# A change to a kernel

A Trainium2 kernel in raw Bass. Each change is traced through the code before it is run; then its result is given, and at the end why.

## The inputs

From the reference program:

~~~python
kernel_name = 'mk_xattn_ffn_d1_seqx_r8_2f834d'
~~~

The reference program's inputs, by name, type and shape:

~~~text
x: float32 [32, 128, 128]
ctx_1024: float32 [32, 128, 128]
L0_xattn_wq_w: float32 [16, 128, 8]
L0_xattn_wq_b: float32 [16, 8]
L0_xattn_wk_w: float32 [16, 128, 8]
L0_xattn_wk_b: float32 [16, 8]
L0_xattn_wv_w: float32 [16, 128, 8]
L0_xattn_wv_b: float32 [16, 8]
L0_xattn_wo_w: float32 [128, 128]
L0_xattn_wo_b: float32 [128]
L0_ffn_norm_w: float32 [128]
L0_ffn_w1: float32 [512, 128]
L0_ffn_w3: float32 [512, 128]
L0_ffn_w2: float32 [128, 512]
L0_ffn_gate_w: float32 [8, 128]
L0_ffn_a1: float32 [8, 16, 128]
L0_ffn_b1: float32 [8, 512, 16]
L0_ffn_a3: float32 [8, 16, 128]
L0_ffn_b3: float32 [8, 512, 16]
L0_ffn_a2: float32 [8, 16, 512]
L0_ffn_b2: float32 [8, 128, 16]
~~~

## The kernel

This version passes the check below. Parts that the changes do not touch are left out, as marked.

~~~python
from contextlib import ExitStack
import concourse.bass as bass
from concourse import mybir
F32 = mybir.dt.float32
F32R = mybir.dt.float32r
BF16 = mybir.dt.bfloat16
U32 = mybir.dt.uint32
ALU = mybir.AluOpType
ACT = mybir.ActivationFunctionType
AX_X = mybir.AxisListType.X
BATCH, SEQ, D = 32, 128, 128
HEADS, DK = 16, 8
FF, EXPERTS, RANK, TOP = 512, 8, 16, 2
ER = EXPERTS * RANK
P = 128
TILES = 4
BLK = TILES * SEQ
BLOCKS = BATCH // TILES
CHUNKS = FF // P
LN_EPS, RMS_EPS = 1e-5, 1e-6
LORA_SCALE = 32.0 / 16.0
STEPS = [(0, 0), (1, 0), (0, 1), (1, 1), (2, 0), (3, 0), (2, 1), (3, 1)]
NSTEPS = len(STEPS)
SECOND = [STEPS.index((c, 1)) for c in range(CHUNKS)]
SILU_RING = 4
A2_ORDER = ((1, 2, 0, 3), (0, 2, 3, 1))
W2_ORDER = (1, 2, 3, 0)
FIRST_A2_ORDER = ((0, 1, 2, 3), (0, 2, 1, 3))
FIRST_W2_ORDER = (1, 0, 2, 3)
LAST_A2_ORDER = ((0, 1, 2, 3), (1, 0, 2, 3))
LAST_W2_ORDER = (1, 0, 3, 2)
WARM = 32
AHEAD = 2
INDICES = TOP * TILES
CHOICE = INDICES // 2 + TILES
WKV, A13, W13, B13, W2A2, B2 = range(6)
TERMS = ((0, 0), (0, 1), (1, 0))
class Signal:
    def __init__(self, sem, per_block, first):
        self.sem, self.per_block = sem, per_block
        self.first = per_block if first is None else first
    def of(self, block, n=None):
        if block == 0:
            return self.first if n is None else n
        return self.first + (block - 1) * self.per_block + (self.per_block if n is None else n)
WHOLE, HALVES = None, (0, 1)
def tiles(i):
    return range(TILES) if i is WHOLE else range(2 * i, 2 * i + 2)
def span(i):
    return slice(0, TILES) if i is WHOLE else slice(2 * i, 2 * i + 2)
def cols(i):
    return slice(0, BLK) if i is WHOLE else slice(i * BLK // 2, (i + 1) * BLK // 2)
def groups(i):
    return slice(0, TILES * HEADS) if i is WHOLE else slice(i * 2 * HEADS, (i + 1) * 2 * HEADS)
def upto(i):
    return None if i is WHOLE else i + 1
def build_program(nc: bass.Bass, x, ctx_t, wkv, query_w, mask_w, attn_w, rows, hidden_w, lora_w, down_w, b2, row_expert, out):
    with ExitStack() as ctx:
        def sb(name, shape, dt=F32):
            return ctx.enter_context(nc.sbuf_tensor(name, shape, dt))
        def psum(name):
            return ctx.enter_context(nc.psum_tensor(name, [P, BLK], F32))
        def sem(name):
            return ctx.enter_context(nc.semaphore(name))
        def signal(name, per_block=1, first=None):
            return Signal(sem(name), per_block, first)
# ... lines 67 to 89 left out
        w2a2 = [sb("w2a2_hi", [P, CHUNKS, D + ER], F32R), sb("w2a2_lo", [P, CHUNKS, D + ER], F32R)]
# ... lines 91 to 142 left out
        act_second = sb("act_second", [P, CHUNKS, BLK])
        w13_raw, b13_raw = act_second[:, 0:2, :], act_second[:, 2:4, :]
        scaled = sb("scaled", [P, 2, BLK])
        b_split = [sb("b_hi", [P, CHUNKS, BLK], F32R), sb("b_lo", [P, CHUNKS, BLK], F32R)]
        z_split = [sb("z_hi", [P, CHUNKS, BLK], F32R), sb("z_lo", [P, CHUNKS, BLK], F32R)]
        v_parts = sb("v_parts", [P, 2, BLK])
# ... lines 149 to 155 left out
        h1_ps = [psum("h1_ps0"), psum("h1_ps1")]
        h3_ps = [psum("h3_ps0"), psum("h3_ps1")]
        z_ps, b_ps = psum("z_ps"), psum("b_ps")
        even_ps, odd_ps = psum("even_ps"), psum("odd_ps")
        pair_a, pair_b = (even_ps, odd_ps), (z_ps, b_ps)
        def xn_t_bank(n, i):
            return pair_a[i] if n == 0 else h1_ps[0] if n < AHEAD else z_ps
        def kv_bank(n, half):
            return h3_ps[half] if n < AHEAD else (b_ps, z_ps)[half]
        def q_bank(n, i):
            return pair_a[i] if n == 0 else h1_ps[1] if n < AHEAD else odd_ps
        def ktv_bank(n, i):
            return pair_b[i] if n == 0 else h1_ps[0] if n < AHEAD else z_ps
        def o_bank(n, i):
            return pair_b[i] if n == 0 else h1_ps[1] if n < AHEAD else b_ps
        def heads_bank(n, i):
            return pair_a[i] if n == 0 else even_ps
        def wo_bank(n, i):
            return pair_b[i] if n == 0 else even_ps
        def tok_bank(n, i):
            return pair_a[i] if n == 0 else odd_ps
        def logits_bank(n, i):
            return pair_b[i] if n == 0 else even_ps
        def u_bank(n, s):
            return (odd_ps, even_ps)[s] if n == 0 else h3_ps[s]
        y_bank, out_bank = even_ps, odd_ps
        last_out, last_turned = (odd_ps, h1_ps[0]), (even_ps, h3_ps[0])
        choice_dram = nc.dram_tensor("choice_dram", (2, P * CHOICE), F32).ap()
        wkv_in = sem("wkv_in")
        query_w_in = sem("query_w_in")
        mask_in = sem("mask_in")
        attn_w_in = sem("attn_w_in")
        rows_in = sem("rows_in")
        hidden_w_in = sem("hidden_w_in")
        lora_w_in = sem("lora_w_in")
        down_w_in = sem("down_w_in")
        b2_in = sem("b2_in")
        x_first = [sem("x_first0"), sem("x_first1")]
        ctx_first = [sem("ctx_first0"), sem("ctx_first1")]
# ... lines 195 to 241 left out
        t_hi_done = signal("t_hi_done", first=2)
        t_lo_done = signal("t_lo_done", first=2)
# ... lines 244 to 269 left out
        silu_done = signal("silu_done", NSTEPS)
        act_done = signal("act_done", NSTEPS)
# ... lines 272 to 276 left out
        b_hi_done = signal("b_hi_done", CHUNKS - 1)
# ... lines 278 to 280 left out
        z_lo_pair = signal("z_lo_pair")
        z_lo_done = signal("z_lo_done", 2)
        a2z_mm = signal("a2z_mm")
        a2b_mm = signal("a2b_mm")
        v_part_done = signal("v_part_done", 2)
        v_done = signal("v_done")
        v_hi_done = signal("v_hi_done")
        v_lo_done = signal("v_lo_done")
        o_t_mm = signal("o_t_mm")
        o_t_done = signal("o_t_done")
        y_mm = signal("y_mm")
        y_done = signal("y_done")
        stored = signal("stored", 16)
        last_v_part = [sem("last_v_part0"), sem("last_v_part1")]
        last_v = sem("last_v")
        last_v_hi = sem("last_v_hi")
        last_v_lo = sem("last_v_lo")
        last_o_t_mm = sem("last_o_t_mm")
        last_o_t = sem("last_o_t")
        last_y_mm = sem("last_y_mm")
        last_y = sem("last_y")
        last_stored = sem("last_stored")
        def chosen_index(k):
            words = chosen[:].bitcast(BF16).rearrange("q (p c) -> q c p", c=2 * CHOICE)
            return words[:, k * TILES:(k + 1) * TILES, :]
        def chosen_gap():
            return chosen[:].rearrange("q (p c) -> q c p", c=CHOICE)[:, INDICES // 2:, :]
        def tile4(ap):
            return ap[:].rearrange("p (t d) -> p t d", t=TILES)
        def flat(ap):
            return ap[:].rearrange("p t d -> p (t d)")
        def as_f32(ap):
            return ap.bitcast(F32)
        PARTS = (slice(0, 2), slice(2, 3), slice(3, 4))
        LAST = BLOCKS - 1
        HALF = BLK // 2
        def half(i):
            return slice(i * HALF, (i + 1) * HALF)
        block = ctx.enter_context(nc.Block())
        @block.sync
        def _(sp):
            def load_x(n):
                if n >= 2:
                    sp.wait_ge(x1_done.sem, x1_done.of(n - 2))
                sp.dma_start(flat(x_in[n % 2]), x[:, n * BLK:(n + 1) * BLK]).then_inc(x_loaded[n % 2].sem, 16)
            def load_ctx(n):
                if n - 1 < AHEAD:
                    sp.wait_ge(kv_mm.sem, kv_mm.of(n - 1))
                else:
                    sp.wait_ge(ctx_lo_done.sem, ctx_lo_done.of(n - 1 - AHEAD))
                sp.dma_start(ctx_in[:], ctx_t[:, n * BLK:(n + 1) * BLK]).then_inc(ctx_loaded.sem, 16)
# ... lines 332 to 340 left out
            def store(n):
                sp.wait_ge(y_done.sem, y_done.of(n))
                sp.dma_start(out[:, n * BLK:(n + 1) * BLK], flat(y)).then_inc(stored.sem, 16)
# ... lines 344 to 373 left out
        def _(pe):
            def turn(dst, src, i=WHOLE):
                for t in tiles(i):
                    mm = nc.tensor.transpose(dst[:, t * P:(t + 1) * P], src(t), ident)
                return mm
            def by_tile(dst, stationary, moving, n=P, i=WHOLE):
                for t in tiles(i):
                    mm = nc.tensor.matmul(dst[:, t * n:(t + 1) * n], stationary(t), moving(t), start=True, stop=True)
                return mm
# ... lines 383 to 422 left out
            def spread_rows():
                pe.wait_ge(rows_in, 16)
                pe.wait_ge(ones_ready, 1)
                nc.tensor.matmul(h1_ps[1][:, 0:3 * P + EXPERTS], ones[:], row_in[:], start=True, stop=True)\
                    .then_inc(rows_mm, 1)
# ... lines 428 to 437 left out
            def keys_times_values(n, i=WHOLE):
                pe.wait_ge(kv_done.sem, kv_done.of(n, upto(i)))
                if n == 1:
                    pe.wait_ge(xn_t_done.sem, xn_t_done.of(1))
                by_tile(ktv_bank(n, i), lambda t: kv[:, t, 0:P], lambda t: kv[:, t, P:2 * P], i=i)\
                    .then_inc(ktv_mm.sem, 1)
            def attention_out(n, i=WHOLE):
                pe.wait_ge(q_t_done.sem, q_t_done.of(n, upto(i)))
                pe.wait_ge(ktv_done.sem, ktv_done.of(n, upto(i)))
                by_tile(o_bank(n, i), lambda t: q_t[:, t * P:(t + 1) * P], lambda t: ktv[:, t, :], i=i)\
                    .then_inc(o_mm.sem, 1)
            def turn_heads(n, i=WHOLE):
                pe.wait_ge(heads_done.sem, heads_done.of(n, upto(i)))
                if n == 1:
                    pe.wait_ge(umf_done.sem, umf_done.of(0))
                elif n > 1:
                    pe.wait_ge(logits_done.sem, logits_done.of(n - 1))
                turn(heads_bank(n, i), lambda t: heads[:, t, :], i).then_inc(heads_t_mm.sem, 1)
            def project(n, i=WHOLE):
                if n == 0:
                    pe.wait_ge(wo_ready, 1)
                pe.wait_ge(heads_t_done.sem, heads_t_done.of(n, upto(i)))
                by_tile(wo_bank(n, i), lambda t: heads_t[:, t * P:(t + 1) * P], lambda t: wo_sb[:], i=i)\
                    .then_inc(wo_mm.sem, 1)
# ... lines 462 to 490 left out
            def first_ratio():
                pe.wait_ge(masks_done.sem, masks_done.of(0, 1))
                pe.wait_ge(e_gap_done.sem, e_gap_done.of(0))
                turn(z_ps, lambda t: e_gap[:, t:t + 1].to_broadcast([P, P])).then_inc(ratio_mm.sem, 1)
# ... lines 495 to 506 left out
            def hidden_bank_free(b, n, s):
# ... lines 508 to 517 left out
                else:
                    pe.wait_ge(silu_done.sem, silu_done.of(b - 1, 7 + n))
            def hidden_base(b, n, s):
                c = STEPS[n][0]
                for i, (w, m) in enumerate(TERMS):
                    nc.tensor.matmul((h1_ps, h3_ps)[s][n % 2][:], w13[w][:, s, c * P:(c + 1) * P],
                                     t_split[b % 2][m][:], start=(i == 0), stop=False, skip_group_check=True)
            def hidden_lora(b, n, s):
# ... lines 526 to 530 left out
                for i, (w, m) in enumerate(((0, 0), (1, 0), (0, 1))):
# ... lines 532 to 535 left out
                    mm = nc.tensor.matmul((h1_ps, h3_ps)[s][n % 2][:], b13[w][:, s, c * P:(c + 1) * P],
                                          um[k][m][:, s, :], start=False, stop=(i == 2), skip_group_check=True)
                mm.then_inc((h1_mm, h3_mm)[s].sem, 1)
            def first_base(n, s):
                pe.wait_ge(w_lo_ready[W13], 1)
                pe.wait_ge(t_hi_done.sem, t_hi_done.of(0))
                pe.wait_ge(t_lo_done.sem, t_lo_done.of(0))
                hidden_bank_free(0, n, s)
                hidden_base(0, n, s)
            def hidden(b, n, halves=(0, 1)):
                if b == 0 and n == 0:
                    pe.wait_ge(w_lo_ready[B13], 1)
                for s in halves:
                    if b > 0 or n >= 2:
                        hidden_bank_free(b, n, s)
                        if STEPS[n][1] == 0:
                            hidden_base(b, n, s)
                    hidden_lora(b, n, s)
            def a2_product(b, c, k):
                order = (FIRST_A2_ORDER if b == 0 else LAST_A2_ORDER if b == LAST else A2_ORDER)[k]
                first, last = order[0], order[-1]
                if c == first:
                    if b == 0:
                        pe.wait_ge(w_lo_ready[W2A2], 1)
                    if b + 2 < BLOCKS:
                        used = (ktv_done, o_shifted)[k]
                        pe.wait_ge(used.sem, used.of(b + 2))
                    else:
                        pe.wait_ge(v_part_done.sem, v_part_done.of(b - 1, k + 1))
                bank, split, lo_pair, lo_done, done = ((z_ps, z_split, z_lo_pair, z_lo_done, a2z_mm),
                                                       (b_ps, b_split, b_lo_pair, b_lo_done, a2b_mm))[k]
                if c < 2:
                    pe.wait_ge(lo_pair.sem, lo_pair.of(b))
                else:
                    pe.wait_ge(lo_done.sem, lo_done.of(b, c - 1))
                for i, (w, m) in enumerate(TERMS):
                    mm = nc.tensor.matmul(bank[:], w2a2[w][:, c, D:D + ER], split[m][:, c, :],
                                          start=(c == first and i == 0), stop=(c == last and i == 2),
                                          skip_group_check=True)
                if c == last:
                    mm.then_inc(done.sem, 1)
            def w2_product(b, c):
                if c < 2:
                    pe.wait_ge(z_lo_pair.sem, z_lo_pair.of(b))
                else:
                    pe.wait_ge(z_lo_done.sem, z_lo_done.of(b, c - 1))
                first = (FIRST_W2_ORDER if b == 0 else LAST_W2_ORDER if b == LAST else W2_ORDER)[0]
                if c == first:
                    if b + 1 < BLOCKS:
                        pe.wait_ge(t_hi_done.sem, t_hi_done.of(b + 1))
                        pe.wait_ge(t_lo_done.sem, t_lo_done.of(b + 1))
                    else:
                        pe.wait_ge(o_t_done.sem, o_t_done.of(b - 1))
                        pe.wait_ge(silu_done.sem, silu_done.of(b))
                        pe.wait_ge(act_done.sem, act_done.of(b))
                for i, (w, m) in enumerate(TERMS):
                    if b < LAST:
                        nc.tensor.matmul(out_bank[:], w2a2[w][:, c, 0:D], z_split[m][:, c, :],
                                         start=(c == first and i == 0), stop=False, skip_group_check=True)
                        continue
                    for h in range(2):
                        nc.tensor.matmul(last_out[h][:, 0:HALF], w2a2[w][:, c, 0:D], z_split[m][:, c, half(h)],
                                         start=(c == first and i == 0), stop=False, skip_group_check=True)
            def b2_product(b):
                if b == 0:
                    pe.wait_ge(w_lo_ready[B2], 1)
                pe.wait_ge(v_hi_done.sem, v_hi_done.of(b))
                pe.wait_ge(v_lo_done.sem, v_lo_done.of(b))
                for i, (w, m) in enumerate(TERMS):
                    mm = nc.tensor.matmul(out_bank[:], b2_split[w][:], v_split[m][:], start=False, stop=(i == 2),
                                          skip_group_check=True)
                mm.then_inc(o_t_mm.sem, 1)
            def tail(b):
                pe.wait_ge(o_t_done.sem, o_t_done.of(b))
                if b + 2 < BLOCKS:
                    pe.wait_ge(x1_done.sem, x1_done.of(b + 2))
                elif b + 1 < BLOCKS:
                    pe.wait_ge(logits_done.sem, logits_done.of(b + 1))
                else:
                    pe.wait_ge(y_done.sem, y_done.of(b - 1))
                turn(y_bank, lambda t: o_t[:, t * P:(t + 1) * P]).then_inc(y_mm.sem, 1)
            def last_b2(i):
                pe.wait_ge(last_v_hi, i + 1)
                pe.wait_ge(last_v_lo, i + 1)
                for j, (w, m) in enumerate(TERMS):
                    mm = nc.tensor.matmul(last_out[i][:, 0:HALF], b2_split[w][:], v_split[m][:, half(i)], start=False,
                                          stop=(j == 2), skip_group_check=True)
                mm.then_inc(last_o_t_mm, 1)
            def last_turn(i):
                pe.wait_ge(last_o_t, i + 1)
                pe.wait_ge(y_done.sem, y_done.of(LAST - 1))
                for t in (2 * i, 2 * i + 1):
                    mm = nc.tensor.transpose(last_turned[i][:, t * P:(t + 1) * P], o_t[:, t * P:(t + 1) * P], ident)
                mm.then_inc(last_y_mm, 1)
            pe.wait_ge(scrap_ready, 1)
            for _ in range(WARM):
# ... lines 632 to 742 left out
            hidden(LAST, 1)
            hidden(LAST, 2)
            hidden(LAST, 3)
            hidden(LAST, 4)
            b2_product(LAST - 1)
            hidden(LAST, 5, (0,))
            hidden(LAST, 5, (1,))
            hidden(LAST, 6)
            a2_product(LAST, 1, 1)
            hidden(LAST, 7)
            tail(LAST - 1)
            a2_product(LAST, 0, 1)
            w2_product(LAST, 1)
            a2_product(LAST, 2, 1)
            a2_product(LAST, 0, 0)
            a2_product(LAST, 3, 1)
            a2_product(LAST, 1, 0)
            a2_product(LAST, 2, 0)
            a2_product(LAST, 3, 0)
            w2_product(LAST, 0)
            w2_product(LAST, 3)
            w2_product(LAST, 2)
            last_b2(0)
            last_b2(1)
            last_turn(0)
            last_turn(1)
        @block.scalar
        def _(sc):
            def normalise(dst, src, scale, bias, done):
                for t in range(TILES):
                    op = nc.scalar.activation(dst[:, t, :], src[:, t, :], ACT.Identity, bias=bias[:, t:t + 1],
                                              scale=scale[:, t:t + 1])
                op.then_inc(done.sem, 1)
            def normal_x(n):
                sc.wait_ge(shift_done.sem, shift_done.of(n))
                if n == 1:
                    sc.wait_ge(xn_t_mm.sem, xn_t_mm.of(0))
                normalise(xn, x_in[n % 2], rstd, shift, xn_done)
            def rows_spread():
                sc.wait_ge(rows_mm, 1)
                nc.scalar.copy(rows_sb[:], h1_ps[1][:, 0:3 * P + EXPERTS]).then_inc(rows_ready, 1)
            def x_turned(n, i=WHOLE):
                sc.wait_ge(xn_t_mm.sem, xn_t_mm.of(n, upto(i)))
                nc.scalar.copy(xn_t[:, cols(i)], xn_t_bank(n, i)[:, cols(i)]).then_inc(xn_t_done.sem, 1)
            def ctx_high(n):
                sc.wait_ge(ctx_loaded.sem, ctx_loaded.of(n))
                sc.wait_ge(kv_mm.sem, kv_mm.of(n - 1))
                nc.scalar.copy(ctx_split[0][:], ctx_in[:]).then_inc(ctx_hi_done.sem, 1)
            def queries(n, i=WHOLE):
                if n == 0:
                    sc.wait_ge(query_w_in, 16)
                sc.wait_ge(q_mm.sem, q_mm.of(n, upto(i)))
                nc.scalar.activation(q_t[:, cols(i)], q_bank(n, i)[:, cols(i)], ACT.Identity, bias=bq_sb[:, 0:1])\
                    .then_inc(q_t_done.sem, 1)
            def exp_o(n, i=WHOLE):
                sc.wait_ge(o_shifted.sem, o_shifted.of(n, upto(i)))
                nc.scalar.activation(e_o[:, groups(i)], e_o[:, groups(i)], ACT.Exp).then_inc(o_exp.sem, 1)
            def heads_turned(n, i=WHOLE):
                sc.wait_ge(heads_t_mm.sem, heads_t_mm.of(n, upto(i)))
                nc.scalar.copy(heads_t[:, cols(i)], heads_bank(n, i)[:, cols(i)]).then_inc(heads_t_done.sem, 1)
            def normal_tok(n):
                sc.wait_ge(shift2_done.sem, shift2_done.of(n))
                normalise(tok, x1[n % 3], rstd2, shift2, tok_done)
            def tok_turned(n, i=WHOLE):
# ... lines 807 to 809 left out
                src = tok_bank(n, i)[:, cols(i)]
                nc.scalar.activation(tok_t[:, cols(i)], src, ACT.Identity, scale=nw_sb[:, 0:1]).then_inc(tok_t_done.sem, 1)
                nc.scalar.activation(t_split[n % 2][0][:, cols(i)], src, ACT.Identity, scale=nw_sb[:, 0:1])\
                    .then_inc(t_hi_done.sem, 1)
            def exp_gap(n):
                sc.wait_ge(gap_done.sem, gap_done.of(n))
                src = gap[:] if n == 0 else choice_gap
                nc.scalar.activation(e_gap[:], src, ACT.Exp).then_inc(e_gap_done.sem, 1)
            def first_spread(k, i):
                done = (onehot_done, onehot_diff)[k]
                sc.wait_ge(done.sem, done.of(0, upto(i)))
                src = onehot[:, 2 * k, span(i)].unsqueeze(3).to_broadcast([P, len(tiles(i)), EXPERTS, RANK])
                nc.scalar.copy(spread[:, k, span(i)], src).then_inc(spread_done.sem, 1)
            def first_masks(i):
                sc.wait_ge(masks_mm.sem, masks_mm.of(0, i + 1))
                nc.scalar.copy(masks[0][:, :, cols(i)], pair_b[i][:].rearrange("p (k c) -> p k c", k=TOP))\
                    .then_inc(masks_done.sem, 1)
            def weight_high(i, loaded, split, raw):
                sc.wait_ge(loaded, 16)
                nc.scalar.copy(split[0][:], raw).then_inc(w_hi_ready[i], 1)
            def silu_table():
                sc.wait_ge(const_pool, 1)
                nc.scalar.activation(table[:], minus_one[:, 0:1], ACT.Silu)
            def first_ratio():
                sc.wait_ge(ratio_mm.sem, ratio_mm.of(0))
                nc.scalar.copy(ratio[:], z_ps[:]).then_inc(ratio_done.sem, 1)
            def exp_ratio(n):
                sc.wait_ge(chosen_in.sem, chosen_in.of(n))
                sc.wait_ge(scaled_done.sem, scaled_done.of(n - 1))
                sc.wait_ge(scaled_last.sem, scaled_last.of(n - 1))
                sc.wait_ge(mask_scaled.sem, mask_scaled.of(n - 1))
                nc.scalar.activation(tile4(ratio), chosen_gap(), ACT.Exp).then_inc(ratio_done.sem, 1)
            def um_high(n, k):
                sc.wait_ge(umf_done.sem, umf_done.of(n, 2 * k + 2))
                nc.scalar.copy(um[k][0][:], umf[k][:]).then_inc(um_hi_done.sem, 1)
            def first_um_high(k, i):
                sc.wait_ge(umf_done.sem, umf_done.of(0, 4 * k + 2 * i + 2))
                nc.scalar.copy(um[k][0][:, :, cols(i)], umf[k][:, :, cols(i)]).then_inc(um_hi_done.sem, 1)
            def silu_step(b, n):
                sc.wait_ge(h1_mm.sem, h1_mm.of(b, n + 1))
                nc.scalar.activation(silu[:, n % SILU_RING, :], h1_ps[n % 2][:], ACT.Silu).then_inc(silu_done.sem, 1)
            def b_high(b, part):
                sc.wait_ge(act_done.sem, act_done.of(b, SECOND[part + 1] + 1))
                nc.scalar.copy(b_split[0][:, PARTS[part], :], act_second[:, PARTS[part], :]).then_inc(b_hi_done.sem, 1)
            def z_high(b, part):
                if part == 0:
                    sc.wait_ge(total_pair.sem, total_pair.of(b))
                else:
                    sc.wait_ge(total_done.sem, total_done.of(b, part))
                nc.scalar.copy(z_split[0][:, PARTS[part], :], act_first[:, PARTS[part], :]).then_inc(z_hi_done.sem, 1)
            def v_high(b):
                sc.wait_ge(v_done.sem, v_done.of(b))
                nc.scalar.copy(v_split[0][:], v[:]).then_inc(v_hi_done.sem, 1)
            def output_t(b):
                sc.wait_ge(o_t_mm.sem, o_t_mm.of(b))
                nc.scalar.copy(o_t[:], out_bank[:]).then_inc(o_t_done.sem, 1)
            def last_high(i):
                sc.wait_ge(last_v, i + 1)
                nc.scalar.copy(v_split[0][:, half(i)], v[:, half(i)]).then_inc(last_v_hi, 1)
            def last_output(i):
                sc.wait_ge(last_o_t_mm, i + 1)
                nc.scalar.copy(o_t[:, half(i)], last_out[i][:, 0:HALF]).then_inc(last_o_t, 1)
# ... lines 872 to 992 left out
        def _(ve):
# ... lines 994 to 1002 left out
            def first_normalise(dst, src, mean_var, rs, rstd_sig, done, i):
                ve.wait_ge(rstd_sig.sem, rstd_sig.of(0, upto(i)))
                for t in tiles(i):
                    op = nc.vector.tensor_scalar(dst[:, t, :], src[:, t, :], mean_var[:, t, 0:1], rs[:, t:t + 1],
                                                 ALU.subtract, ALU.mult)
                op.then_inc(done.sem, 1)
# ... lines 1009 to 1026 left out
            def mask_ktv(n, i=WHOLE):
                if n == 0:
                    ve.wait_ge(mask_in, 16)
                ve.wait_ge(ktv_mm.sem, ktv_mm.of(n, upto(i)))
                nc.vector.tensor_tensor(ktv[:, span(i)], tile4(ktv_bank(n, i))[:, span(i)],
                                        mask_sb.unsqueeze(1).to_broadcast([P, len(tiles(i)), P]), ALU.mult)\
                    .then_inc(ktv_done.sem, 1)
            def top_of_o(n, i=WHOLE):
                ve.wait_ge(o_mm.sem, o_mm.of(n, upto(i)))
                o = o_bank(n, i)[:].rearrange("p (g k) -> p g k", k=DK)[:, groups(i)]
                nc.vector.tensor_reduce(top_o[:, groups(i)], o, AX_X, ALU.max).then_inc(top_o_done.sem, 1)
# ... lines 1038 to 1045 left out
            def sum_exp(n, i=WHOLE):
                ve.wait_ge(o_exp.sem, o_exp.of(n, upto(i)))
                nc.vector.tensor_reduce(sum_o[:, groups(i)], e_o[:, groups(i)], AX_X, ALU.add).then_inc(sum_o_done.sem, 1)
                ve.wait_ge(sum_o_done.sem, sum_o_done.of(n, upto(i)))
                nc.vector.reciprocal(rec_o[:, groups(i)], sum_o[:, groups(i)]).then_inc(rec_o_done.sem, 1)
            def residual(n, i=WHOLE):
                ve.wait_ge(wo_mm.sem, wo_mm.of(n, upto(i)))
                nc.vector.tensor_tensor(x1[n % 3][:, span(i)], tile4(wo_bank(n, i))[:, span(i)],
                                        x_in[n % 2][:, span(i)], ALU.add).then_inc(x1_done.sem, 1)
            def moments_x1(n, i=WHOLE):
                ve.wait_ge(x1_done.sem, x1_done.of(n, upto(i)))
                if n == 1:
                    ve.wait_ge(var2_done.sem, var2_done.of(0))
                moments(x1[n % 3], stats2, mv2, stats2_done, mv2_done, n, i)
# ... lines 1060 to 1078 left out
            def first_gap():
                ve.wait_ge(top_l_done.sem, top_l_done.of(0))
                nc.vector.tensor_tensor(gap[:], top_l[:, :, 1], top_l[:, :, 0], ALU.subtract).then_inc(gap_done.sem, 1)
            def choose(n):
                ve.wait_ge(top_l_done.sem, top_l_done.of(n))
                for t in range(TILES):
                    op = nc.vector.max_index(top_i[:, t, :], top_l[:, t, :], logits[:, t, :])
                op.then_inc(top_i_done.sem, 1)
# ... lines 1087 to 1112 left out
            def first_weight(n):
                ve.wait_ge(e_gap_done.sem, e_gap_done.of(n))
                nc.vector.tensor_scalar(den[:], e_gap[:], 1.0, None, ALU.add).then_inc(den_done.sem, 1)
                ve.wait_ge(den_done.sem, den_done.of(n))
                nc.vector.reciprocal(w_first[n % 2][:], den[:]).then_inc(w_first_done.sem, 1)
            def first_mask_u(k, i):
                ve.wait_ge(masks_done.sem, masks_done.of(0, i + 1))
                ve.wait_ge(u_mm.sem, u_mm.of(0))
                for s in range(2):
                    nc.vector.scalar_tensor_tensor(out=umf[k][:, s, cols(i)], in0=u_bank(0, s)[:, cols(i)],
                                                   scalar=LORA_SCALE, in1=masks[0][:, k, cols(i)], op0=ALU.mult,
                                                   op1=ALU.mult).then_inc(umf_done.sem, 1)
            def first_um_low(i):
                ve.wait_ge(um_hi_done.sem, um_hi_done.of(0, i + 1))
                nc.vector.tensor_tensor(um[0][1][:, :, cols(i)], umf[0][:, :, cols(i)],
                                        as_f32(um[0][0][:, :, cols(i)]), ALU.subtract).then_inc(um_first_lo.sem, 1)
# ... lines 1129 to 1137 left out
            def um_low(n):
                ve.wait_ge(um_hi_done.sem, um_hi_done.of(n, 1))
                nc.vector.tensor_tensor(um[0][1][:], umf[0][:], as_f32(um[0][0][:]), ALU.subtract)\
                    .then_inc(um_first_lo.sem, 1)
            def act_step(b, n):
                c, k = STEPS[n]
                if b > 0 and k == 0 and c < 2:
                    ve.wait_ge(z_lo_pair.sem, z_lo_pair.of(b - 1))
                if b > 0 and k == 1 and c < 2:
                    ve.wait_ge(b_lo_pair.sem, b_lo_pair.of(b - 1))
                if b > 0 and k == 1 and c == 2:
                    ve.wait_ge(scaled_done.sem, scaled_done.of(b - 1))
                ve.wait_ge(silu_done.sem, silu_done.of(b, n + 1))
                ve.wait_ge(h3_mm.sem, h3_mm.of(b, n + 1))
                nc.vector.tensor_tensor((act_first, act_second)[k][:, c, :], silu[:, n % SILU_RING, :],
                                        h3_ps[n % 2][:], ALU.mult).then_inc(act_done.sem, 1)
            def scale_last(b):
                ve.wait_ge(total_pair.sem, total_pair.of(b))
                ve.wait_ge(act_done.sem, act_done.of(b))
                nc.vector.tensor_tensor(scaled[:, 1, :], act_second[:, 3, :], ratio[:], ALU.mult)\
                    .then_inc(scaled_last.sem, 1)
            def total(b, c):
                if c == 2:
                    ve.wait_ge(scaled_done.sem, scaled_done.of(b))
                else:
                    ve.wait_ge(scaled_last.sem, scaled_last.of(b))
                nc.vector.tensor_tensor(act_first[:, c, :], act_first[:, c, :], scaled[:, c - 2, :], ALU.add)\
                    .then_inc(total_done.sem, 1)
            def b_low(b, part):
                ve.wait_ge(b_hi_done.sem, b_hi_done.of(b, part + 1))
                nc.vector.tensor_tensor(b_split[1][:, PARTS[part], :], act_second[:, PARTS[part], :],
                                        as_f32(b_split[0][:, PARTS[part], :]), ALU.subtract).then_inc(b_lo_done.sem, 1)
            def z_low(b, part):
                ve.wait_ge(z_hi_done.sem, z_hi_done.of(b, part + 1))
                nc.vector.tensor_tensor(z_split[1][:, PARTS[part], :], act_first[:, PARTS[part], :],
                                        as_f32(z_split[0][:, PARTS[part], :]), ALU.subtract).then_inc(z_lo_done.sem, 1)
            def v_part(b, k):
                done = (a2z_mm, a2b_mm)[k]
                ve.wait_ge(done.sem, done.of(b))
                if k == 1:
                    ve.wait_ge(mask_scaled.sem, mask_scaled.of(b))
# ... lines 1179 to 1183 left out
            def finish(b):
                ve.wait_ge(y_mm.sem, y_mm.of(b))
                ve.wait_ge(w_first_done.sem, w_first_done.of(b))
                if b > 0:
                    ve.wait_ge(stored.sem, stored.of(b - 1))
                for t in range(TILES):
                    op = nc.vector.scalar_tensor_tensor(out=y[:, t, :], in0=y_bank[:, t * P:(t + 1) * P],
                                                        scalar=w_first[b % 2][:, t:t + 1], in1=x1[b % 3][:, t, :],
                                                        op0=ALU.mult, op1=ALU.add)
                op.then_inc(y_done.sem, 1)
            def round_ident():
                ve.wait_ge(query_w_in, 16)
                nc.vector.tensor_copy(ident_bf[:], ident).then_inc(ident_bf_ready, 1)
            def wo_with_bias():
                ve.wait_ge(attn_w_in, 16)
                ve.wait_ge(rows_ready, 1)
                nc.vector.scalar_tensor_tensor(out=wo_sb[:], in0=bo_sb, scalar=1.0 / HEADS, in1=wo_raw,
                                               op0=ALU.mult, op1=ALU.add).then_inc(wo_ready, 1)
            def norm_weight():
                ve.wait_ge(attn_w_in, 16)
                nc.vector.tensor_scalar(nw_sb[:], nw_raw, (1.0 + RMS_EPS) ** -0.5, None, ALU.mult).then_inc(nw_ready, 1)
            def first_diff_low():
                ve.wait_ge(um_hi_done.sem, um_hi_done.of(0))
                nc.vector.tensor_tensor(um[1][1][:], umf[1][:], as_f32(um[1][0][:]), ALU.subtract)\
                    .then_inc(um_diff_lo.sem, 1)
            def last_part(k, i):
                done = (a2z_mm, a2b_mm)[k]
                ve.wait_ge(done.sem, done.of(LAST))
                if k == 1:
                    ve.wait_ge(mask_scaled.sem, mask_scaled.of(LAST))
                ve.wait_ge(v_done.sem, v_done.of(LAST - 1))
                nc.vector.scalar_tensor_tensor(out=v_parts[:, k, half(i)], in0=(z_ps, b_ps)[k][:, half(i)],
                                               scalar=LORA_SCALE, in1=masks[LAST % 2][:, k, half(i)],
                                               op0=ALU.mult, op1=ALU.mult).then_inc(last_v_part[k], 1)
            def last_sum(i):
                ve.wait_ge(last_v_part[0], i + 1)
                ve.wait_ge(last_v_part[1], i + 1)
                nc.vector.tensor_tensor(v[:, half(i)], v_parts[:, 0, half(i)], v_parts[:, 1, half(i)], ALU.add)\
                    .then_inc(last_v, 1)
            def last_low(i):
                ve.wait_ge(last_v_hi, i + 1)
                nc.vector.tensor_tensor(v_split[1][:, half(i)], v[:, half(i)], as_f32(v_split[0][:, half(i)]),
                                        ALU.subtract).then_inc(last_v_lo, 1)
            def last_finish(i):
                ve.wait_ge(last_y_mm, i + 1)
                ve.wait_ge(w_first_done.sem, w_first_done.of(LAST))
                ve.wait_ge(stored.sem, stored.of(LAST - 1))
                for t in (2 * i, 2 * i + 1):
                    op = nc.vector.scalar_tensor_tensor(out=y[:, t, :], in0=last_turned[i][:, t * P:(t + 1) * P],
                                                        scalar=w_first[LAST % 2][:, t:t + 1],
                                                        in1=x1[LAST % 3][:, t, :], op0=ALU.mult, op1=ALU.add)
                op.then_inc(last_y, 1)
# ... lines 1236 to 1359 left out
                first_weight(b + 1)
            act_step(LAST, 0)
            act_step(LAST, 1)
            act_step(LAST, 2)
            act_step(LAST, 3)
            act_step(LAST, 4)
            act_step(LAST, 5)
            act_step(LAST, 6)
            b_low(LAST, 1)
            act_step(LAST, 7)
            scale_last(LAST)
            total(LAST, 2)
            b_low(LAST, 2)
            total(LAST, 3)
            z_low(LAST, 1)
            last_part(1, 0)
            z_low(LAST, 2)
            finish(LAST - 1)
            last_part(0, 0)
            last_part(0, 1)
            last_sum(0)
            last_part(1, 1)
            last_sum(1)
            last_low(0)
            last_low(1)
            last_finish(0)
            last_finish(1)
        @block.gpsimd
        def _(pool):
            def inverse_root(mean_var, var_out, neg, rs, sh, var_sig, rstd_sig, shift_sig, n, eps):
                nc.gpsimd.tensor_tensor(neg[:], mean_var[:, :, 0], minus_one[:], ALU.mult)
                nc.gpsimd.tensor_tensor(var_out[:], mean_var[:, :, 1], eps[:], ALU.add).then_inc(var_sig.sem, 1)
                pool.wait_ge(var_sig.sem, var_sig.of(n))
                nc.gpsimd.tensor_tensor(rs[:], var_out[:], minus_half[:], ALU.pow).then_inc(rstd_sig.sem, 1)
                pool.wait_ge(rstd_sig.sem, rstd_sig.of(n))
                nc.gpsimd.tensor_tensor(sh[:], neg[:], rs[:], ALU.mult).then_inc(shift_sig.sem, 1)
            def first_root(mean_var, var_out, rs, mv_sig, var_sig, rstd_sig, eps, i):
                pool.wait_ge(mv_sig.sem, mv_sig.of(0, i + 1))
                nc.gpsimd.tensor_tensor(var_out[:, span(i)], mean_var[:, span(i), 1], eps[:, span(i)], ALU.add)\
                    .then_inc(var_sig.sem, 1)
                pool.wait_ge(var_sig.sem, var_sig.of(0, i + 1))
                nc.gpsimd.tensor_tensor(rs[:, span(i)], var_out[:, span(i)], minus_half[:, span(i)], ALU.pow)\
                    .then_inc(rstd_sig.sem, 1)
            def first_rstd_x(i):
                first_root(mv, var_eps, rstd, mv_done, var_done, rstd_done, eps_ln, i)
            def first_rstd_x1(i):
                first_root(mv2, var_eps2, rstd2, mv2_done, var2_done, rstd2_done, eps_rms, i)
            def rstd_x(n):
                pool.wait_ge(mv_done.sem, mv_done.of(n))
                pool.wait_ge(xn_done.sem, xn_done.of(n - 1))
                inverse_root(mv, var_eps, neg_mean, rstd, shift, var_done, rstd_done, shift_done, n, eps_ln)
            def rstd_x1(n):
                pool.wait_ge(mv2_done.sem, mv2_done.of(n))
                pool.wait_ge(tok_done.sem, tok_done.of(n - 1))
                inverse_root(mv2, var_eps2, neg_mean2, rstd2, shift2, var2_done, rstd2_done, shift2_done, n, eps_rms)
            def low(i, split, raw):
                pool.wait_ge(w_hi_ready[i], 1)
                nc.gpsimd.tensor_tensor(split[1][:], raw, as_f32(split[0][:]), ALU.subtract).then_inc(w_lo_ready[i], 1)
            def ctx_low(n):
                pool.wait_ge(ctx_hi_done.sem, ctx_hi_done.of(n - AHEAD))
                nc.gpsimd.tensor_tensor(ctx_split[1][:], ctx_in[:], as_f32(ctx_split[0][:]), ALU.subtract)\
                    .then_inc(ctx_lo_done.sem, 1)
            def norm_heads(n, i=WHOLE):
                pool.wait_ge(rec_o_done.sem, rec_o_done.of(n, upto(i)))
                rec = rec_o[:, groups(i)]
                nc.gpsimd.tensor_tensor(heads[:].rearrange("p t (h k) -> p (t h) k", k=DK)[:, groups(i)],
# ... lines 1426 to 1428 left out
            def choice_words(n):
                pool.wait_ge(top_i_done.sem, top_i_done.of(n))
                if n > 1:
                    pool.wait_ge(choice_out.sem, choice_out.of(n - 1))
                    pool.wait_ge(e_gap_done.sem, e_gap_done.of(n - 1))
                nc.gpsimd.tensor_tensor(choice_gap, top_l[:, :, 1], top_l[:, :, 0], ALU.subtract)\
                    .then_inc(gap_done.sem, 1)
                pool.wait_ge(gap_done.sem, gap_done.of(n))
                nc.gpsimd.tensor_copy(choice_index.rearrange("p (k t) -> p t k", k=TOP), top_i[:, :, 0:TOP])\
                    .then_inc(choice_done.sem, 1)
            def um_low(n):
                pool.wait_ge(um_hi_done.sem, um_hi_done.of(n))
                nc.gpsimd.tensor_tensor(um[1][1][:], umf[1][:], as_f32(um[1][0][:]), ALU.subtract)\
                    .then_inc(um_diff_lo.sem, 1)
            def scale_mask(b):
                pool.wait_ge(umf_done.sem, umf_done.of(b))
                pool.wait_ge(ratio_done.sem, ratio_done.of(b))
                nc.gpsimd.tensor_tensor(masks[b % 2][:, 1, :], masks[b % 2][:, 1, :], ratio[:], ALU.mult)\
                    .then_inc(mask_scaled.sem, 1)
            def v_sum(b):
                pool.wait_ge(v_part_done.sem, v_part_done.of(b))
                nc.gpsimd.tensor_tensor(v[:], v_parts[:, 0, :], v_parts[:, 1, :], ALU.add).then_inc(v_done.sem, 1)
            def v_low(b):
                pool.wait_ge(v_hi_done.sem, v_hi_done.of(b))
                nc.gpsimd.tensor_tensor(v_split[1][:], v[:], as_f32(v_split[0][:]), ALU.subtract)\
                    .then_inc(v_lo_done.sem, 1)
            def scale_step(b, c):
                if c == 0 and b > 0:
                    pool.wait_ge(total_done.sem, total_done.of(b - 1))
                pool.wait_ge(act_done.sem, act_done.of(b, SECOND[c] + 1))
                nc.gpsimd.tensor_tensor(scaled[:, c % 2, :], act_second[:, c, :], ratio[:], ALU.mult)\
                    .then_inc(scaled_done.sem, 1)
            def total_first(b):
                pool.wait_ge(scaled_done.sem, scaled_done.of(b, 2))
                nc.gpsimd.tensor_tensor(act_first[:, 0:2, :], act_first[:, 0:2, :], scaled[:], ALU.add)\
                    .then_inc(total_pair.sem, 1)
            def b_low(b):
                pool.wait_ge(b_hi_done.sem, b_hi_done.of(b, 1))
                nc.gpsimd.tensor_tensor(b_split[1][:, PARTS[0], :], act_second[:, PARTS[0], :],
                                        as_f32(b_split[0][:, PARTS[0], :]), ALU.subtract).then_inc(b_lo_pair.sem, 1)
            def z_low(b):
                pool.wait_ge(z_hi_done.sem, z_hi_done.of(b, 1))
                nc.gpsimd.tensor_tensor(z_split[1][:, PARTS[0], :], act_first[:, PARTS[0], :],
                                        as_f32(z_split[0][:, PARTS[0], :]), ALU.subtract).then_inc(z_lo_pair.sem, 1)
            nc.gpsimd.memset(scrap[:], 1.0).then_inc(scrap_ready, 1)
            nc.gpsimd.memset(ones[:], 1.0).then_inc(ones_ready, 1)
            nc.gpsimd.memset(eps_ln[:], LN_EPS)
            nc.gpsimd.memset(eps_rms[:], LN_EPS * RMS_EPS / (1.0 + RMS_EPS))
            nc.gpsimd.memset(minus_one[:], -1.0)
            nc.gpsimd.memset(minus_half[:], -0.5).then_inc(const_pool, 1)
            pool.wait_ge(const_pool, 1)
            first_rstd_x(0)
            first_rstd_x(1)
# ... lines 1482 to 1525 left out
                    norm_heads(b + 2)
                if b + 3 < BLOCKS:
                    ctx_low(b + 3)
            v_sum(LAST - 1)
            scale_mask(LAST)
            v_low(LAST - 1)
            scale_step(LAST, 0)
            scale_step(LAST, 1)
            total_first(LAST)
            b_low(LAST)
            z_low(LAST)
            scale_step(LAST, 2)
_OUT = "out_dram"
def kernel(**inputs):
    import numpy as np
    import concourse.bacc as bacc
    from concourse.bass_utils import run_bass_kernel_spmd
    a = {k: np.asarray(v) for k, v in inputs.items()}
    at, ff = (lambda n: a["L0_xattn_" + n]), (lambda n: a["L0_ffn_" + n])
    def heads_side_by_side(w):
        return w.transpose(1, 0, 2).reshape(D, HEADS * DK)
    head_mask = np.kron(np.eye(HEADS), np.ones((DK, DK))).astype(np.float32) * np.float32(DK ** -0.5)
    arrays = {
        "x": a["x"].transpose(1, 0, 2).reshape(SEQ, BATCH * D),
        "ctx_t": a["ctx_1024"].transpose(2, 0, 1).reshape(D, BATCH * SEQ),
        "wkv": np.concatenate([heads_side_by_side(at("wk_w")), heads_side_by_side(at("wv_w"))], axis=1),
        "query_w": np.concatenate([heads_side_by_side(at("wq_w")), np.eye(P, dtype=np.float32),
                                   at("wq_b").reshape(HEADS * DK, 1)], axis=1),
        "mask_w": head_mask,
        "attn_w": np.concatenate([at("wo_w").T, ff("norm_w").reshape(D, 1), ff("gate_w").T,
                                  ff("a1").reshape(ER, D).T, ff("a3").reshape(ER, D).T], axis=1),
        "rows": np.concatenate([at("wk_b").reshape(-1), at("wv_b").reshape(-1), at("wo_b"),
                                np.arange(EXPERTS, dtype=np.float32)]),
        "hidden_w": np.stack([ff("w1").T, ff("w3").T], axis=1),
        "lora_w": np.stack([ff(n).transpose(0, 2, 1).reshape(ER, FF) for n in ("b1", "b3")], axis=1),
        "down_w": np.concatenate([ff("w2").T, ff("a2").reshape(ER, FF).T], axis=1)
        .reshape(CHUNKS, P, D + ER).transpose(1, 0, 2),
        "b2": ff("b2").transpose(0, 2, 1).reshape(ER, D),
        "row_expert": np.repeat(np.arange(EXPERTS, dtype=np.float32), RANK).reshape(ER, 1),
    }
    nc = bacc.Bacc("TRN2", target_bir_lowering=False, num_devices=1)
    feed, args = {}, []
    for name, value in arrays.items():
        value = np.ascontiguousarray(value)
        feed[f"in_{name}_dram"] = value
        args.append(nc.dram_tensor(f"in_{name}_dram", value.shape, mybir.dt.from_np(value.dtype), kind="ExternalInput").ap())
    args.append(nc.dram_tensor(_OUT, (SEQ, BATCH * D), F32, kind="ExternalOutput").ap())
    build_program(nc, *args)
    r = run_bass_kernel_spmd(nc, [feed], core_ids=[0])
    return r.results[0][_OUT].reshape(SEQ, BATCH, D).transpose(1, 0, 2)
~~~

## The check

Each version is built for the chip and then run in the instruction-level simulator with its race detector on. The run must end, and the outputs must be finite and agree with the reference within bounds. A version can fail by a data race, a semaphore race, a deadlock, NaN or inf, wrong values, a read of memory that it has not written, or a refusal by the build. The simulator fills memory that was never written with NaN and refuses most reads of bytes that still belong to an earlier tile.

## Change 1, to the kernel above

~~~diff
--- before.py
+++ after.py
@@ -28,7 +28,7 @@
 FIRST_A2_ORDER = ((0, 1, 2, 3), (0, 2, 1, 3))
 FIRST_W2_ORDER = (1, 0, 2, 3)
 LAST_A2_ORDER = ((0, 1, 2, 3), (1, 0, 2, 3))
-LAST_W2_ORDER = (1, 0, 3, 2)
+LAST_W2_FIRST = 1
 WARM = 32
 AHEAD = 2
 INDICES = TOP * TILES
@@ -179,7 +179,7 @@
         def u_bank(n, s):
             return (odd_ps, even_ps)[s] if n == 0 else h3_ps[s]
         y_bank, out_bank = even_ps, odd_ps
-        last_out, last_turned = (odd_ps, h1_ps[0]), (even_ps, h3_ps[0])
+        last_out, last_turned, last_z = (odd_ps, h1_ps[0]), (even_ps, h3_ps[0]), (z_ps, h3_ps[1])
         choice_dram = nc.dram_tensor("choice_dram", (2, P * CHOICE), F32).ap()
         wkv_in = sem("wkv_in")
         query_w_in = sem("query_w_in")
@@ -291,6 +291,8 @@
         y_mm = signal("y_mm")
         y_done = signal("y_done")
         stored = signal("stored", 16)
+        last_b_lo = sem("last_b_lo")
+        last_a2z_mm = sem("last_a2z_mm")
         last_v_part = [sem("last_v_part0"), sem("last_v_part1")]
         last_v = sem("last_v")
         last_v_hi = sem("last_v_hi")
@@ -566,8 +568,21 @@
                                                        (b_ps, b_split, b_lo_pair, b_lo_done, a2b_mm))[k]
                 if c < 2:
                     pe.wait_ge(lo_pair.sem, lo_pair.of(b))
+                elif b == LAST and (c, k) == (3, 1):
+                    pe.wait_ge(last_b_lo, 1)
                 else:
                     pe.wait_ge(lo_done.sem, lo_done.of(b, c - 1))
+                if b == LAST and k == 0:
+                    if c == first:
+                        pe.wait_ge(act_done.sem, act_done.of(LAST))
+                    for h in range(2):
+                        for i, (w, m) in enumerate(TERMS):
+                            mm = nc.tensor.matmul(last_z[h][:, 0:HALF], w2a2[w][:, c, D:D + ER],
+                                                  split[m][:, c, half(h)], start=(c == first and i == 0),
+                                                  stop=(c == last and i == 2), skip_group_check=True)
+                        if c == last:
+                            mm.then_inc(last_a2z_mm, 1)
+                    return
                 for i, (w, m) in enumerate(TERMS):
                     mm = nc.tensor.matmul(bank[:], w2a2[w][:, c, D:D + ER], split[m][:, c, :],
                                           start=(c == first and i == 0), stop=(c == last and i == 2),
@@ -579,23 +594,27 @@
                     pe.wait_ge(z_lo_pair.sem, z_lo_pair.of(b))
                 else:
                     pe.wait_ge(z_lo_done.sem, z_lo_done.of(b, c - 1))
-                first = (FIRST_W2_ORDER if b == 0 else LAST_W2_ORDER if b == LAST else W2_ORDER)[0]
+                first = (FIRST_W2_ORDER if b == 0 else W2_ORDER)[0]
                 if c == first:
-                    if b + 1 < BLOCKS:
-                        pe.wait_ge(t_hi_done.sem, t_hi_done.of(b + 1))
-                        pe.wait_ge(t_lo_done.sem, t_lo_done.of(b + 1))
+                    pe.wait_ge(t_hi_done.sem, t_hi_done.of(b + 1))
+                    pe.wait_ge(t_lo_done.sem, t_lo_done.of(b + 1))
+                for i, (w, m) in enumerate(TERMS):
+                    nc.tensor.matmul(out_bank[:], w2a2[w][:, c, 0:D], z_split[m][:, c, :],
+                                     start=(c == first and i == 0), stop=False, skip_group_check=True)
+            def last_w2(c, h):
+                if c < 2:
+                    pe.wait_ge(z_lo_pair.sem, z_lo_pair.of(LAST))
+                else:
+                    pe.wait_ge(z_lo_done.sem, z_lo_done.of(LAST, c - 1))
+                if c == LAST_W2_FIRST:
+                    if h == 0:
+                        pe.wait_ge(o_t_done.sem, o_t_done.of(LAST - 1))
                     else:
-                        pe.wait_ge(o_t_done.sem, o_t_done.of(b - 1))
-                        pe.wait_ge(silu_done.sem, silu_done.of(b))
-                        pe.wait_ge(act_done.sem, act_done.of(b))
+                        pe.wait_ge(silu_done.sem, silu_done.of(LAST))
+                        pe.wait_ge(act_done.sem, act_done.of(LAST))
                 for i, (w, m) in enumerate(TERMS):
-                    if b < LAST:
-                        nc.tensor.matmul(out_bank[:], w2a2[w][:, c, 0:D], z_split[m][:, c, :],
-                                         start=(c == first and i == 0), stop=False, skip_group_check=True)
-                        continue
-                    for h in range(2):
-                        nc.tensor.matmul(last_out[h][:, 0:HALF], w2a2[w][:, c, 0:D], z_split[m][:, c, half(h)],
-                                         start=(c == first and i == 0), stop=False, skip_group_check=True)
+                    nc.tensor.matmul(last_out[h][:, 0:HALF], w2a2[w][:, c, 0:D], z_split[m][:, c, half(h)],
+                                     start=(c == LAST_W2_FIRST and i == 0), stop=False, skip_group_check=True)
             def b2_product(b):
                 if b == 0:
                     pe.wait_ge(w_lo_ready[B2], 1)
@@ -752,17 +771,21 @@
             hidden(LAST, 7)
             tail(LAST - 1)
             a2_product(LAST, 0, 1)
-            w2_product(LAST, 1)
+            last_w2(1, 0)
             a2_product(LAST, 2, 1)
             a2_product(LAST, 0, 0)
+            a2_product(LAST, 1, 0)
             a2_product(LAST, 3, 1)
-            a2_product(LAST, 1, 0)
             a2_product(LAST, 2, 0)
             a2_product(LAST, 3, 0)
-            w2_product(LAST, 0)
-            w2_product(LAST, 3)
-            w2_product(LAST, 2)
+            last_w2(0, 0)
+            last_w2(2, 0)
+            last_w2(3, 0)
+            last_w2(1, 1)
+            last_w2(0, 1)
+            last_w2(2, 1)
             last_b2(0)
+            last_w2(3, 1)
             last_b2(1)
             last_turn(0)
             last_turn(1)
@@ -1207,12 +1230,14 @@
                 nc.vector.tensor_tensor(um[1][1][:], umf[1][:], as_f32(um[1][0][:]), ALU.subtract)\
                     .then_inc(um_diff_lo.sem, 1)
             def last_part(k, i):
-                done = (a2z_mm, a2b_mm)[k]
-                ve.wait_ge(done.sem, done.of(LAST))
                 if k == 1:
+                    ve.wait_ge(a2b_mm.sem, a2b_mm.of(LAST))
                     ve.wait_ge(mask_scaled.sem, mask_scaled.of(LAST))
+                else:
+                    ve.wait_ge(last_a2z_mm, i + 1)
                 ve.wait_ge(v_done.sem, v_done.of(LAST - 1))
-                nc.vector.scalar_tensor_tensor(out=v_parts[:, k, half(i)], in0=(z_ps, b_ps)[k][:, half(i)],
+                src = last_z[i][:, 0:HALF] if k == 0 else b_ps[:, half(i)]
+                nc.vector.scalar_tensor_tensor(out=v_parts[:, k, half(i)], in0=src,
                                                scalar=LORA_SCALE, in1=masks[LAST % 2][:, k, half(i)],
                                                op0=ALU.mult, op1=ALU.mult).then_inc(last_v_part[k], 1)
             def last_sum(i):
@@ -1369,18 +1394,17 @@
             act_step(LAST, 7)
             scale_last(LAST)
             total(LAST, 2)
-            b_low(LAST, 2)
             total(LAST, 3)
             z_low(LAST, 1)
+            z_low(LAST, 2)
             last_part(1, 0)
-            z_low(LAST, 2)
+            last_part(1, 1)
             finish(LAST - 1)
             last_part(0, 0)
+            last_sum(0)
             last_part(0, 1)
-            last_sum(0)
-            last_part(1, 1)
+            last_low(0)
             last_sum(1)
-            last_low(0)
             last_low(1)
             last_finish(0)
             last_finish(1)
@@ -1466,6 +1490,10 @@
                 pool.wait_ge(b_hi_done.sem, b_hi_done.of(b, 1))
                 nc.gpsimd.tensor_tensor(b_split[1][:, PARTS[0], :], act_second[:, PARTS[0], :],
                                         as_f32(b_split[0][:, PARTS[0], :]), ALU.subtract).then_inc(b_lo_pair.sem, 1)
+            def last_b_low():
+                pool.wait_ge(b_hi_done.sem, b_hi_done.of(LAST, 3))
+                nc.gpsimd.tensor_tensor(b_split[1][:, PARTS[2], :], act_second[:, PARTS[2], :],
+                                        as_f32(b_split[0][:, PARTS[2], :]), ALU.subtract).then_inc(last_b_lo, 1)
             def z_low(b):
                 pool.wait_ge(z_hi_done.sem, z_hi_done.of(b, 1))
                 nc.gpsimd.tensor_tensor(z_split[1][:, PARTS[0], :], act_first[:, PARTS[0], :],
@@ -1535,6 +1563,7 @@
             b_low(LAST)
             z_low(LAST)
             scale_step(LAST, 2)
+            last_b_low()
 _OUT = "out_dram"
 def kernel(**inputs):
     import numpy as np
~~~

### Trace

**1. Hunks in order.**
- Constants: `LAST_W2_ORDER` goes, `LAST_W2_FIRST = 1` comes.
- Banks: `last_z = (z_ps, h3_ps[1])`.
- Semaphores: `last_b_lo` and `last_a2z_mm` are added.
- `a2_product`: in block LAST=7, (c,k)=(3,1) waits on `last_b_lo`; k=0 is split into two 256-column halves in two banks, counted on `last_a2z_mm`.
- `w2_product` loses its LAST branch; `last_w2(c, h)` takes it over, one half per call.
- The PE tail is reordered.
- `last_part` reads `last_z` for k=0.
- Vector tail: `b_low(LAST, 2)` is removed, and the `z_low`, `last_part`, `last_sum` and `last_low` calls are reordered.
- Pool: `last_b_low` is defined and called last.

**2. Is `h3_ps[1]` free when the second z half first writes it?**
The last hidden step is n=7, and n%2=1, so `h3_ps[1]` holds its s=1 product. The reader is `act_step(LAST, 7)`. At c=0, k=0 PE executes `pe.wait_ge(act_done.sem, act_done.of(LAST))`, the eighth increment of the block, attached to that multiply. SiLU reads only h1 banks. `u_bank(7, 1)` is also this bank, but its use precedes the hidden writes. The wait closes it.

**3. Accumulation flags of the split z group.**
The calls for k=0 run c=0,1,2,3, and `LAST_A2_ORDER[0]` is (0,1,2,3), so first=0 and last=3. For c=0, h=0 writes `z_ps[:, 0:256]` with start at i=0; h=1 starts in `h3_ps[1]`. The Trainium skill's PSUM page says a first matmul clears bits over its whole bank on the quadrants written; here each half has its own bank, so neither clears the other. Between these calls PE writes `b_ps` in a2(3,1), whose group began at c=1 with start; a third bank. All twelve products of each half are present. The wait on `v_part_done.of(6, 1)` still precedes the `z_ps` start, because the early `return` lies below it.

**4. Does the increment mean the right half?**
At c=3, h=0's last matmul raises `last_a2z_mm` to 1 and h=1's raises it to 2. The TensorE page states that matmuls complete in program order. `last_part(0, 0)` waits for 1 and reads `z_ps[:, 0:256]`, while PE may be writing `h3_ps[1]`: different banks. `last_part(0, 1)` waits for 2 and reads `h3_ps[1][:, 0:256]` against mask columns 256:512. Those are the columns `half(1)` that fed it. Nothing later writes `z_ps` or `h3_ps[1]`; `last_turned` uses `even_ps` and `h3_ps[0]`.

**5. Who still waits on `a2z_mm` for LAST?**
The return skips `mm.then_inc(done.sem, 1)` for k=0 in block 7. The printed waits are in `v_part`, which serves earlier blocks, and the old `last_part`, now replaced. For k=1, `a2b_mm` is still raised at c=3. No printed wait is orphaned.

**6. The moved low part of b, chunk 3.**
`last_b_low` waits `b_hi_done.of(LAST, 3)`; per-block count is CHUNKS-1=3, so all three `b_high` copies have run. The third waited for `act_done.of(LAST, 8)`, as SECOND[3]=7. So both sources, `act_second[:, 3:4]` and `b_split[0][:, 3:4]`, are written. The destination is the same slice the removed Vector call wrote, and operands are SBUF only, legal for GpSimd.
Write after read: a2(6, 3, 1) on PE read those bytes. `h3_mm` for (LAST, 7) leads to `act_done`, then `b_hi_done`, then Pool. `b2_product(LAST - 1)`, which needs v from both a2 groups of block 6, precedes hidden 7 on PE. So the old reads are complete.
PE reads the new bytes only after `pe.wait_ge(last_b_lo, 1)`. Chunk 2 still waits `b_lo_done.of(LAST, 1)`, supplied by the kept `b_low(LAST, 1)`. No printed wait asks for the removed increment.

**7. Can Pool or Scalar create a cycle through that move?**
Scalar's tail order is left out (lines 872 to 992). The old Vector order put `b_low(LAST, 2)`, needing `b_high(LAST, 2)`, before `total(LAST, 3)`, needed by `z_high(LAST, 2)`. A passing Scalar queue therefore cannot hold `b_high(2)` behind `z_high(2)`. If it is behind `z_high(1)`, that needs `total(LAST, 2)`, which needs the third scaled product from `scale_step(LAST, 2)`, issued before `last_b_low`. No loop.

**8. PE and Vector tails run together.**
PE: a2(0,1), w2(1,0), a2(2,1), a2(0,0), a2(1,0), a2(3,1), a2(2,0), a2(3,0).
Vector: totals 2 and 3, `z_low` 1 and 2, then `last_part(1, 0)`, which needs a2(3,1) and hence Pool. The `z_low` calls need only Scalar copies of totals, so they finish without PE. a2(2,0) and a2(3,0) need `z_lo_done` 1 and 2, both issued ahead of `last_part`. `finish(LAST - 1)` needs `tail(LAST - 1)`, already issued on PE. `last_part(0, 0)` then needs a2(3,0). No circular wait.
Then `last_sum(0)`, `last_part(0, 1)`, `last_low(0)` needs `last_high(0)`, which needs `last_v` 1, already issued. `last_sum(1)` raises it to 2, then `last_low(1)`. If Scalar interleaves `last_output(0)` before `last_high(1)`, `last_b2(0)` needs only the first-half values, so that also moves.

**9. The split w2 group.**
h=0: c=1,0,2,3 into `odd_ps`, start at c=1 after `o_t_done.of(LAST - 1)`, so `output_t` has read it. h=1: c=1,0,2,3 into `h1_ps[0]`, start after `silu_done.of(LAST)`, covering the step-6 read. `last_b2(0)` comes after all four h=0 calls. `last_w2(3, 1)` comes before `last_b2(1)`. While Scalar reads `odd_ps` after `last_o_t_mm` 1, PE writes `h1_ps[0]`: separate banks. `last_turn(1)` writes `h3_ps[0]`, whose step-6 reader was covered by the act wait.

**10. Reuse of `v_parts`, `v` and `v_split`; semaphore counts.**
`last_part` keeps `v_done.of(LAST - 1)`. Old readers of `v` are v_high and v_low of block 6, awaited by `b2_product(LAST - 1)` on PE before any a2 group of LAST completes. `last_sum(i)` waits on both `last_v_part` semaphores at i+1; each is incremented only by Vector, in i order. `last_low(0)` reads `v` through `last_v` and `last_v_hi`. Each new semaphore has one incrementing engine. The reuse of `v_parts` is closed by `ve.wait_ge(v_done.sem, v_done.of(LAST - 1))`.

**11. Leftovers.**
`w2_product` now always indexes b+1; the printed LAST calls are all `last_w2`. The calls in lines 632 to 742 are not visible. SBUF does not grow; two semaphores are added, and the full total cannot be formed from the printed text.

**12. Weighing.**
No fault is found. The riskiest new access is the z half in `h3_ps[1]`, closed by `act_done.of(LAST)` before its first write and `last_a2z_mm` before its read. The remaining doubt is the unseen Scalar order, largely bounded by step 7. The forecast is that the version passes.

Verdict before the run: it passes the check (chance of passing: 91 in 100).

### Result

The version passed the check. It also gave the right result on a Trainium2 chip.

## Why change 1 passed

A near version failed with a data race:

~~~text
PsumBankConflict: PSUM bank conflict (core 0): DVE READ(z_ps) and the earlier PE WRITE(z_ps) both use PSUM bank 4, partitions 0-31, and nothing orders them: the earlier instruction is PE instruction #1313 and engine DVE is only synchronized with PE instructions through #1310.
Prior Instruction I-1996 :  PE Matmult out=[dt.float32@z_ps_set+256:[[512, 128], [1, 256]]] in=[dt.float32r@z_hi_set+1792:[[2048, 128], [1, 256]], dt.float32r@w2a2_lo_set+896:[[1024, 128], [1, 128]]] start_tensor_calc=False stop_tensor_calc=True tile_size=(128, 128) tile_position=(0, 0)  update:S[last_a2z_mm]++1
[cut]
~~~

From that version to this one:

~~~diff
--- before.py
+++ after.py
@@ -180,5 +180,5 @@
             return (odd_ps, even_ps)[s] if n == 0 else h3_ps[s]
         y_bank, out_bank = even_ps, odd_ps
-        last_out, last_turned = (odd_ps, h1_ps[0]), (even_ps, h3_ps[0])
+        last_out, last_turned, last_z = (odd_ps, h1_ps[0]), (even_ps, h3_ps[0]), (z_ps, h3_ps[1])
         choice_dram = nc.dram_tensor("choice_dram", (2, P * CHOICE), F32).ap()
         wkv_in = sem("wkv_in")
@@ -573,10 +573,14 @@
                 else:
                     pe.wait_ge(lo_done.sem, lo_done.of(b, c - 1))
-                if b == LAST and k == 0 and c == last:
+                if b == LAST and k == 0:
+                    if c == first:
+                        pe.wait_ge(act_done.sem, act_done.of(LAST))
                     for h in range(2):
                         for i, (w, m) in enumerate(TERMS):
-                            mm = nc.tensor.matmul(bank[:, half(h)], w2a2[w][:, c, D:D + ER], split[m][:, c, half(h)],
-                                                  start=False, stop=(i == 2), skip_group_check=True)
-                        mm.then_inc(last_a2z_mm, 1)
+                            mm = nc.tensor.matmul(last_z[h][:, 0:HALF], w2a2[w][:, c, D:D + ER],
+                                                  split[m][:, c, half(h)], start=(c == first and i == 0),
+                                                  stop=(c == last and i == 2), skip_group_check=True)
+                        if c == last:
+                            mm.then_inc(last_a2z_mm, 1)
                     return
                 for i, (w, m) in enumerate(TERMS):
@@ -1233,5 +1237,6 @@
                     ve.wait_ge(last_a2z_mm, i + 1)
                 ve.wait_ge(v_done.sem, v_done.of(LAST - 1))
-                nc.vector.scalar_tensor_tensor(out=v_parts[:, k, half(i)], in0=(z_ps, b_ps)[k][:, half(i)],
+                src = last_z[i][:, 0:HALF] if k == 0 else b_ps[:, half(i)]
+                nc.vector.scalar_tensor_tensor(out=v_parts[:, k, half(i)], in0=src,
                                                scalar=LORA_SCALE, in1=masks[LAST % 2][:, k, half(i)],
                                                op0=ALU.mult, op1=ALU.mult).then_inc(last_v_part[k], 1)
~~~

The place most likely to break is `last_part(0, 0)`. It reads the first z half on the Vector engine while PE may still be writing the second half. The wait is `ve.wait_ge(last_a2z_mm, i + 1)`, so for i=0 it passes once the h=0 products finish and leaves the last chunk's h=1 products unordered. That is sound because of `last_z = ... (z_ps, h3_ps[1])`, which puts the halves in different PSUM banks.

In the near version both halves of the last chunk went to `bank[:, half(h)]`, that is `z_ps`. The message shows a Matmult output at offset 256, carrying `S[last_a2z_mm]++1`, as PE #1313. DVE was synchronised only through #1310, three matmuls earlier, which matches the three h=1 `TERMS`. The columns were disjoint but the bank was the same, so the run failed.

The deciding rule is in the Trainium skill's PSUM page and agrees with the message: two engines must be ordered per bank and quadrant, even at disjoint columns.

The borrowed bank is made free by `pe.wait_ge(act_done.sem, act_done.of(LAST))` before the first half product, since `act_step(LAST, 7)` reads `h3_ps[1]`. Dropping that wait is not run.

The trace in hindsight. Step 4 decided it: value 1 of `last_a2z_mm` licenses only the `z_ps` read, and the second half is in `h3_ps[1]`. Steps 2 and 3 supply the free bank and the separate start flags. Recounted: twelve products per half (four chunks, three terms), SECOND[3] is 7, two new semaphores.

Step 7 rested on Scalar's left-out tail order, reasoned from the old Vector order, and step 11 left the calls in the omitted PE lines open. The simulator pass settles both for the check, and the chip gave the right result.

To carry over. When a PSUM product is split into halves so that Vector can read one while PE writes the other, check that the halves lie in different banks (or quadrants), since disjoint columns do not suffice, and that each borrowed bank's last reader is awaited before the first write.
